# A change to a kernel

A Trainium2 kernel in raw Bass for eight cores. Each change is traced through the code before it is run; then its result is given, and at the end why.

## The reference

~~~python
import numpy as np
import jax
import jax.numpy as jnp
def _softmax(x, axis=-1):
    return jax.nn.softmax(x, axis=axis)
def _gelu(x):
    return jax.nn.gelu(x, approximate=True)
def _silu(x):
    return jax.nn.silu(x)
def _sigmoid(x):
    return jax.nn.sigmoid(x)
def _layernorm(x, axis=-1, eps=1e-5):
    m = jnp.mean(x, axis=axis, keepdims=True)
    v = jnp.var(x, axis=axis, keepdims=True)
    return (x - m) / jnp.sqrt(v + eps)
def _scatter_add(tgt, idx, src, axis=0):
    return tgt.at[idx].add(src)
def _segment_sum(src, seg, n):
    return jax.ops.segment_sum(src, seg, n)
kernel_name = 'mk_seq_postln_d1_jaxref_1024_78b8cc'
def setup_inputs(seed: int = 0):
    np.random.seed(seed)
    _w = jnp.asarray
    def _L0_attn_setup():
        import jax, jax.numpy as jnp
        import numpy as np
        from math import sqrt
        D_MODEL = 1024
        NUM_HEADS = 16
        MASK_VAL = -100000000.0
        def _proj_heads(x, w, h):
            d = w.shape[0] // h
            w = w.reshape(h, d, w.shape[1])
            return jnp.einsum('bsi,hdi->bhsd', x, w)
        key = jax.random.key(seed)
        k1, k2, k3, k4, k5 = jax.random.split(key, 5)
        scale = 1.0 / sqrt(D_MODEL)
        return {'in_features': jax.random.normal(k1, (2, 2048, D_MODEL), dtype=jnp.float32), 'q_proj_weight': jax.random.normal(k2, (D_MODEL, D_MODEL), dtype=jnp.float32) * scale, 'k_proj_weight': jax.random.normal(k3, (D_MODEL, D_MODEL), dtype=jnp.float32) * scale, 'v_proj_weight': jax.random.normal(k4, (D_MODEL, D_MODEL), dtype=jnp.float32) * scale, 'o_proj_weight': jax.random.normal(k5, (D_MODEL, D_MODEL), dtype=jnp.float32) * scale}
    _L0_attn_in = _L0_attn_setup()
    def _L0_ffn_setup():
        import jax, jax.numpy as jnp
        import numpy as np
        DIM = 1024
        def _reference_tuple_inner(x, W_r, W_k, W_v, mu_r, mu_k):
            B, T, C = x.shape
            x_prev = jnp.concatenate([jnp.zeros((B, 1, C), x.dtype), x[:, :-1, :]], axis=1)
            xr = mu_r * x + (1.0 - mu_r) * x_prev
            xk = mu_k * x + (1.0 - mu_k) * x_prev
            r = jax.nn.sigmoid(jnp.einsum('btc,dc->btd', xr, W_r))
            k = jnp.einsum('btc,dc->btd', xk, W_k)
            k_act = jnp.square(jax.nn.relu(k))
            out = r * jnp.einsum('btc,dc->btd', k_act, W_v)
            new_state = x[:, -1, :]
            return (out, new_state)
        key = jax.random.key(seed)
        ks = jax.random.split(key, 6)
        B, T, C = (8, 2048, DIM)
        x = jax.random.normal(ks[0], (B, T, C), dtype=jnp.float32)
        s = 1.0 / np.sqrt(C)
        W_r = jax.random.uniform(ks[1], (C, C), jnp.float32, -s, s)
        W_k = jax.random.uniform(ks[2], (C, C), jnp.float32, -s, s)
        W_v = jax.random.uniform(ks[3], (C, C), jnp.float32, -s, s)
        mu_r = jax.random.uniform(ks[4], (C,), jnp.float32)
        mu_k = jax.random.uniform(ks[5], (C,), jnp.float32)
        return {'x': x, 'W_r': W_r, 'W_k': W_k, 'W_v': W_v, 'mu_r': mu_r, 'mu_k': mu_k}
    _L0_ffn_in = _L0_ffn_setup()
    _d = {
        "L0_attn_in_features": _L0_attn_in["in_features"],
        "L0_attn_q_proj_weight": _L0_attn_in["q_proj_weight"],
        "L0_attn_k_proj_weight": _L0_attn_in["k_proj_weight"],
        "L0_attn_v_proj_weight": _L0_attn_in["v_proj_weight"],
        "L0_attn_o_proj_weight": _L0_attn_in["o_proj_weight"],
        "L0_ffn_W_r": _L0_ffn_in["W_r"],
        "L0_ffn_W_k": _L0_ffn_in["W_k"],
        "L0_ffn_W_v": _L0_ffn_in["W_v"],
        "L0_ffn_mu_r": _L0_ffn_in["mu_r"],
        "L0_ffn_mu_k": _L0_ffn_in["mu_k"],
    }
    _x0 = _d["L0_attn_in_features"]
    _d["L0_attn_in_features"] = jax.random.normal(jax.random.fold_in(jax.random.key(seed), 1), (16, 2048, 1024), dtype=_x0.dtype)
    del _x0
    return _d
def reference(L0_attn_in_features, L0_attn_q_proj_weight, L0_attn_k_proj_weight, L0_attn_v_proj_weight, L0_attn_o_proj_weight, L0_ffn_W_r, L0_ffn_W_k, L0_ffn_W_v, L0_ffn_mu_r, L0_ffn_mu_k):
    def _L0_attn_ref(in_features, q_proj_weight, k_proj_weight, v_proj_weight, o_proj_weight):
        import jax, jax.numpy as jnp
        import numpy as np
        from math import sqrt
        D_MODEL = 1024
        NUM_HEADS = 16
        MASK_VAL = -100000000.0
        def _proj_heads(x, w, h):
            d = w.shape[0] // h
            w = w.reshape(h, d, w.shape[1])
            return jnp.einsum('bsi,hdi->bhsd', x, w)
        h = NUM_HEADS
        b, s, _ = in_features.shape
        q = _proj_heads(in_features, q_proj_weight, h)
        k = _proj_heads(in_features, k_proj_weight, h)
        v = _proj_heads(in_features, v_proj_weight, h)
        d_k = q.shape[-1]
        mask = jnp.triu(jnp.full((s, s), MASK_VAL, dtype=q.dtype), k=1)[None, None]
        scores = jnp.einsum('bhqd,bhkd->bhqk', q, k) / sqrt(d_k) + mask
        attn = jax.nn.softmax(scores, axis=-1)
        out = jnp.einsum('bhqk,bhkd->bhqd', attn, v)
        out = out.transpose(0, 2, 1, 3).reshape(b, s, -1)
        return jnp.einsum('bsv,mv->bsm', out, o_proj_weight)
    def _L0_ffn_ref(x, W_r, W_k, W_v, mu_r, mu_k):
        import jax, jax.numpy as jnp
        import numpy as np
        DIM = 1024
        def _reference_tuple_inner(x, W_r, W_k, W_v, mu_r, mu_k):
            B, T, C = x.shape
            x_prev = jnp.concatenate([jnp.zeros((B, 1, C), x.dtype), x[:, :-1, :]], axis=1)
            xr = mu_r * x + (1.0 - mu_r) * x_prev
            xk = mu_k * x + (1.0 - mu_k) * x_prev
            r = jax.nn.sigmoid(jnp.einsum('btc,dc->btd', xr, W_r))
            k = jnp.einsum('btc,dc->btd', xk, W_k)
            k_act = jnp.square(jax.nn.relu(k))
            out = r * jnp.einsum('btc,dc->btd', k_act, W_v)
            new_state = x[:, -1, :]
            return (out, new_state)
        return _reference_tuple_inner(x, W_r, W_k, W_v, mu_r, mu_k)[0]
    x = L0_attn_in_features
    x = _layernorm(x + _L0_attn_ref(x, L0_attn_q_proj_weight, L0_attn_k_proj_weight, L0_attn_v_proj_weight, L0_attn_o_proj_weight), axis=-1)
    x = _layernorm(x + _L0_ffn_ref(x, L0_ffn_W_r, L0_ffn_W_k, L0_ffn_W_v, L0_ffn_mu_r, L0_ffn_mu_k), axis=-1)
    return x
~~~

## The kernel

This version passes the check below. Parts that the changes do not touch are left out, as marked.

~~~python
import numpy as np
import ml_dtypes
from contextlib import ExitStack
import concourse.bass as bass
import concourse.mybir as mybir
from concourse.bass_utils import run_bass_kernel_spmd
F32 = mybir.dt.float32
BF16 = mybir.dt.bfloat16
I32 = mybir.dt.int32
AF = mybir.ActivationFunctionType
ALU = mybir.AluOpType
SEQS = 2
T = 2048
D = 1024
NCH = 8
SPW = 512
NSP = T // SPW
G = SEQS * NSP
# ... lines 19 to 25 left out
NR = 3
# ... lines 27 to 29 left out
XALT = (1,)
DENSE = 1.75
HALF = DENSE / 2
AGE = 3.0
class Ctr:
    def __init__(self, ctx, nc, name):
        self.h = ctx.enter_context(nc.semaphore(name))
        self.v = 0
    def inc(self, instr, by, when):
        instr.then_inc(self.h, by)
        self.v += by
        return (self, self.v, when)
class Lane:
# ... lines 43 to 47 left out
    def need(self, *toks):
        for t in toks:
            if t is None:
                continue
            c, v, when = t
            self.clock = max(self.clock, when)
            if self.seen.get(c, 0) < v:
                self.e.wait_ge(c.h, v)
                self.seen[c] = v
    def done(self, instr, us=0.0):
        self.clock += us
        return self.c.inc(instr, 1, self.clock + 0.1)
    def dma(self, ctr, instr, us):
        self.clock += 0.6
        return ctr.inc(instr, 16, self.clock + us)
def build_nc():
    nc = bass.Bass("TRN2", target_bir_lowering=False)
    x_h = nc.dram_tensor("x", [SEQS, T, D], F32, kind="ExternalInput").ap()
    xt_h = nc.dram_tensor("xt", [G, 128, NCH * SPW], F32, kind="ExternalInput").ap()
    w_h = {n: nc.dram_tensor(n, [2, 128, NCH * 512], F32, kind="ExternalInput").ap()
# ... lines 68 to 76 stand in the diff
        def sb(name, shape, dt):
            return ctx.enter_context(nc.sbuf_tensor(name, shape, dt))
        def ps(name, cols):
            return ctx.enter_context(nc.psum_tensor(name, [128, cols], F32))
        PE = Lane(nc.tensor, Ctr(ctx, nc, "s_pe"))
        VE = Lane(nc.vector, Ctr(ctx, nc, "s_ve"))
        SE = Lane(nc.scalar, Ctr(ctx, nc, "s_se"))
        GP = Lane(nc.gpsimd, Ctr(ctx, nc, "s_gp"))
        SY = Lane(nc.sync, None)
        ring = [sb(f"ring{i}", [128, NCH * 512], BF16) for i in range(RING)]
        Kt = sb("Kt", [128, NPAIR * T], BF16)
        Vt = sb("Vt", [128, 16 * D], BF16)
        xT_f = sb("xT", [128, NCH * SPW // 2], F32)
        xT_s = xT_f[:].bitcast(BF16)
# ... lines 91 to 106 stand in the diff
        idf = sb("idf_s", [128, 128], F32)
        tri = sb("tri_s", [128, 128], BF16)
        ones = sb("ones", [128, 32], BF16)
        murs = sb("murs", [128, 8], F32)
        muks = sb("muks", [128, 8], F32)
        ln = {key: {n: sb(f"{n}_{key}", [128, w], F32) for n, w in
                    [("stats", 48), ("mv", 8), ("v", 4), ("h", 4), ("y", 4), ("t", 4)]} for key in "ab"}
        S = [ps(f"S{i}", 1024) for i in range(2)]
        PVb = ps("PVb", 512)
# ... lines 116 to 121 stand in the diff
        wlc = [Ctr(ctx, nc, f"wc{i}") for i in range(RING)]
        wlk = Ctr(ctx, nc, "wk")
        wst = [Ctr(ctx, nc, f"ws{i}") for i in range(RING + 2)]
        xsl = [Ctr(ctx, nc, f"xl{i}") for i in range(8)]
        dgs = [Ctr(ctx, nc, f"dg{i}") for i in range(NB)]
# ... lines 127 to 144 stand in the diff
                    bg.pop(i)
                    fn()
                    i = 0
                else:
                    i += 1
        x1l = Vt[:, 0:2 * 520 * NCH].bitcast(F32)
        tml = Kt[:, 8192:8192 + 2 * SPW * NCH].bitcast(F32)
        banks = [DB[0][:], DB[1][:]]
        bank_free = {}
        dn = [0]
        def next_bank():
            return dn[0] % len(banks)
        def dense_bank():
            b = next_bank()
            dn[0] += 1
            PE.need(bank_free.get(b))
# ... lines 161 to 185 stand in the diff
        order = [(st, 0) for st in START]
        for g in range(1, G):
            order += stages(g)
            if g + 1 < G and (g + 1) % NSP == 0:
                order += [("V0", g + 1), ("V1", g + 1)]
        order += [(st, G - 1) for st in ("O", "F", "RV")]
        uses = [w for st, _ in order for w in HALVES[st]]
# ... lines 193 to 251 left out
        def evict(t, dst, src, *frees, relu=False):
            ve = max([VE.clock, t[2]] + [f[2] for f in frees if f]) + 0.74
            se = max([SE.clock, t[2]] + [f[2] for f in frees if f]) + 0.62
            if ve <= se:
                VE.need(t, *frees)
                return VE.done(nc.vector.tensor_scalar(out=dst, in0=src, scalar1=0.0, scalar2=None,
                                                       op0=ALU.max) if relu else
                               nc.vector.tensor_copy(out=dst, in_=src), 0.74)
            SE.need(t, *frees)
            return SE.done(nc.scalar.activation(out=dst, in_=src, func=AF.Relu) if relu else
                           nc.scalar.copy(out=dst, in_=src), 0.62)
        SY.dma(cst, nc.sync.dma_start(out=idf[:], in_=idf_h), 2.0)
        SY.dma(cst, nc.sync.dma_start(out=tri[:], in_=tri_h), 2.0)
# ... lines 265 to 270 stand in the diff
                    cast_at[0] = max(cast_at[0], GP.clock) + 2.0
                    c = slice(1024 * q, 1024 * q + 1024)
                    tok[("xt", g)] = t = GP.dma(xtq[q], GP.e.dma_start(
                        out=xT[g][:, c], in_=xt_h[g][:, c]), cast_at[0] - GP.clock)
                    tok[("xtq", g, 2 * q)] = tok[("xtq", g, 2 * q + 1)] = t
            elif g < G:
                if g in XALT:
                    GP.need(tok[("vfmm", g - 3)] if g > 3 else None)
# ... lines 279 to 286 left out
        def xtile(g, u):
            if g < G - 1:
                return x1[u][:]
            return (xT_f if u < 2 else QO_f[g % 2 ^ 1])[:, D * (u % 2):D * (u % 2) + D]
        def load_x(g, u):
            s, t0 = x_rows(g, u)
# ... lines 293 to 311 left out
        def dense_mm(b, lhs, rhs, cch):
            w = 128 // groups[0]
            for r in range(0, 128, w):
                mi = nc.tensor.matmul(out=b[r:r + w], lhsT=lhs[:, r:r + w], rhs=rhs,
                                      start=(cch == 0), stop=(cch == NCH - 1))
            return mi
        def qk_item(which, g, dch, wn, rel=True):
            c = g % NSP
            def run():
                b = dense_bank()
                if wn < len(START):
                    PE.need(tok[("wq", wn, dch % 4)])
                else:
                    PE.need(have(("w", wn)))
                for cch in range(NCH):
                    if cch == NCH // 2:
                        PE.clock += HALF
                        yield
                    PE.need(tok.get(("xtq", g, cch), have(("xt", g))))
                    o = 1024 * (dch % 4) + 128 * cch
                    mi = dense_mm(banks[b], wtile(wn)[:, o:o + 128], xT[g][:, SPW * cch:SPW * cch + SPW], cch)
                t = PE.done(mi, HALF)
                xt_read(g, t)
                fill(t[2])
                if which == "Q":
                    old = tok.get(("omm", g - 2))
                    dst = QO[g % 2][:, SPW * dch:SPW * dch + SPW]
                else:
                    old = tok.get(("pair_s", g - 1, dch)) if c == 0 else None
                    dst = Kt[:, T * dch + SPW * c:T * dch + SPW * c + SPW]
                bank_free[b] = tok[(which, g, dch)] = evict(t, dst, banks[b], old)
                if dch % 4 == 3 and rel:
                    release_weight(wn, t)
            return run
        def v_item(g, half, u, wn, rel=True):
            i = 4 * (g % NSP) + u
            def run():
                b = dense_bank()
                PE.need(have(("xt", g)), have(("w", wn)) if wn >= len(START) else None)
                for cch in range(NCH):
                    if cch == NCH // 2:
                        PE.clock += HALF
                        yield
                    PE.need(tok.get(("wq", wn, cch // 2)))
                    mi = dense_mm(banks[b], xT[g][:, SPW * cch + 128 * u:SPW * cch + 128 * u + 128],
                                  wtile(wn)[:, 512 * cch:512 * cch + 512], cch)
                t = PE.done(mi, HALF)
                fill(t[2])
                bank_free[b] = tok[("V", g, half, u)] = evict(
                    t, Vt[:, D * i + 512 * half:D * i + 512 * half + 512], banks[b],
                    tok.get(("attn_mm", g - 1)) if g % NSP == 0 else None)
                xt_read(g, t)
                if u == 3 and rel:
                    release_weight(wn, t)
            return run
        def part(g, u):
            return (0, 1, 2, 3) if g < G - 1 else (0, 1) if u < 2 else (2, 3)
# ... lines 369 to 396 left out
        def ln_stats(key, g, u, half, src):
# ... lines 398 to 403 left out
            if seen.count(u) == 2:
                VE.need(t)
                tok[(key, "aggr", g)] = ta = VE.done(nc.vector.bn_aggr(
                    out=ln[key]["mv"][:, 2 * u:2 * u + 2], in_=ln[key]["stats"][:, 12 * u:12 * u + 12]), 0.25)
                if len(seen) == 2 * len(us):
                    later(VE, 3.0, lambda: ln_rstd(key, g, us), ta, first=g == G - 1)
        def ln_apply(key, g, u):
            VE.need(tok[(key, "rstd", g, part(g, u))])
            tok[(key, "x", g, u)] = t = VE.done(nc.vector.tensor_scalar(
                out=xtile(g, u), in0=xtile(g, u), scalar1=ln[key]["mv"][:, 2 * u:2 * u + 1],
# ... lines 414 to 419 stand in the diff
                    pv_unit()
                b = dense_bank()
                if g < G - 1:
                    PE.need(have(("Oall", g)))
                else:
                    PE.need(*[have(("Opair", g, tt)) for tt in range(NPAIR - 1)], tok[("Olast", u)])
                PE.need(have(("w", wn)))
                for cch in range(NCH):
                    if cch == NCH // 2:
                        PE.clock += HALF
                        yield
                    mi = dense_mm(banks[b], QO[g % 2][:, SPW * cch + 128 * u:SPW * cch + 128 * u + 128],
                                  wtile(wn)[:, 512 * cch:512 * cch + 512], cch)
                t = PE.done(mi, HALF)
                fill(t[2])
                VE.need(t, have(("x", g, u)))
                bank_free[b] = tz = VE.done(
                    nc.vector.tensor_tensor(out=xtile(g, u)[:, 512 * half:512 * half + 512],
                                            in0=banks[b], in1=xtile(g, u)[:, 512 * half:512 * half + 512],
                                            op=ALU.add), 0.75)
                later(VE, 0.7, lambda: ln_stats("a", g, u, half, tz), tz)
                if u == 3:
                    release_weight(wn, t)
                    if half == 1:
                        tok[("omm", g)] = t
                        if g == G - 2:
# ... lines 446 to 498 stand in the diff
            v = 128 * us[0]
            c0 = SPW * ch + v
            x1k = x1l[:, 520 * ch + v:520 * ch + v + n + 1]
            tmk = tml[:, SPW * ch + v:SPW * ch + v + n]
# ... lines 503 to 509 stand in the diff
                for u in us:
                    PE.need(have(("a", "x", g, u)))
                    w = 128 * (u - us[0])
                    mi = nc.tensor.transpose(out=banks[b][:, w:w + 128],
                                             in_=xtile(g, u)[:, 128 * ch:128 * ch + 128],
                                             identity=idf[:])
                t = PE.done(mi, 0.11 * len(us))
                fill(t[2])
                bank_free[b] = tc = evict(t, x1k[:, 1:n + 1], banks[b][:, 0:n], tok[("attn_mm", g)])
                def change():
                    GP.need(tc, tok[("edge", g)], tok.get(("x1l", ch)))
                    tok[("x1l", ch)] = tc
                    tt = GP.done(nc.gpsimd.tensor_tensor(
                        out=tmk, in0=x1k[:, 1:n + 1], in1=x1k[:, 0:n], op=ALU.subtract), 0.1 + n / 512)
                    later(VE, 0.1 + n / 750, lambda: mixk(tt), tt, first=True)
                def mixk(tt):
                    VE.need(tt, tok.get(("fmm", g - 1)))
                    tok[("mixed", g, us, ch)] = VE.done(nc.vector.scalar_tensor_tensor(
                        out=xk[:, c0:c0 + n], in0=tmk, scalar=muks[:, ch:ch + 1],
                        in1=x1k[:, 0:n], op0=ALU.mult, op1=ALU.add), 0.1 + n / 750)
                    later(VE, 0.1 + n / 750, mixr, first=True)
                def mixr():
                    VE.need(tok.get(("rmm", g - 1)))
                    tok[("xr", g, us, ch)] = VE.done(nc.vector.scalar_tensor_tensor(
                        out=xr[:, c0:c0 + n], in0=tmk, scalar=murs[:, ch:ch + 1],
                        in1=x1k[:, 0:n], op0=ALU.mult, op1=ALU.add), 0.1 + n / 750)
                later(GP, 0.1 + n / 512, change, tc, first=True)
                yield
            return run
        def f_item(g, kch, us, wn):
            n = 128 * len(us)
            v = 128 * us[0]
            def run():
# ... lines 543 to 550 stand in the diff
                        PE.clock += HALF * n / 512
                        yield
                    o = 1024 * (kch % 4) + 128 * cch
                    mi = dense_mm(banks[b][:, 0:n], wtile(wn)[:, o:o + 128],
                                  xk[:, SPW * cch + v:SPW * cch + v + n], cch)
# ... lines 556 to 563 stand in the diff
                if kch % 4 == 3 and us[-1] == 3:
                    release_weight(wn, t)
                    if kch == 7:
                        tok[("fmm", g)] = t
            return run
        rn = [0]
        def rv_item(g, half, u, wr_n, wv_n):
            def run_r():
                b = dense_bank()
# ... lines 573 to 580 stand in the diff
                        PE.clock += HALF
                        yield
                    mi = dense_mm(banks[b], xr[:, SPW * cch + 128 * u:SPW * cch + 128 * u + 128],
# ... lines 584 to 590 stand in the diff
                    release_weight(wr_n, t)
                    if half == 1:
                        tok[("rmm", g)] = t
            def run_v():
                b = dense_bank()
                n = tok[("rn", g, half, u)]
                for kch in range(NCH):
                    PE.need(tok[("kact", g, part(g, u), kch)])
                PE.need(have(("w", wv_n)))
                for cch in range(NCH):
                    if cch == NCH // 2:
                        PE.clock += HALF
                        yield
                    mi = dense_mm(banks[b], kact[:, SPW * cch + 128 * u:SPW * cch + 128 * u + 128],
                                  wtile(wv_n)[:, 512 * cch:512 * cch + 512], cch)
                t = PE.done(mi, HALF)
                fill(t[2])
                VE.need(t, tok[("tanh", n)])
                bank_free[b] = tg = VE.done(nc.vector.scalar_tensor_tensor(
# ... lines 610 to 616 stand in the diff
                                                       in1=xh, op0=ALU.mult, op1=ALU.add), 0.77)
                    later(VE, 0.7, lambda: ln_stats("b", g, u, half, tw), tw)
                later(VE, 0.7, resid, tg)
                if u == 3:
                    release_weight(wv_n, t)
                    if half == 1:
                        tok[("vfmm", g)] = t
                        if g + 3 in XALT:
                            later(GP, 0.5, lambda: load_xt(g + 3), t)
            return [run_r, run_v]
        def store(g, u):
            s, t0 = x_rows(g, u)
            SY.need(tok[("b", "x", g, u)])
            tok[("ystore", g, u)] = ty = SY.dma(
                ysem[u], SY.e.dma_start(out=y_h[s, t0:t0 + 128, :], in_=xtile(g, u)), 5.0)
# ... lines 632 to 636 left out
        def s_unit(g, t, js):
            unit = []
            for j in js:
                d = j - 4 * (g % NSP)
                q0 = 128 * d if d > 0 else 0
# ... lines 642 to 646 left out
                for hh in range(2):
                    r = slice(64 * hh, 64 * hh + 64)
                    mi = nc.tensor.matmul(
# ... lines 650 to 666 left out
            def mask():
                k0 = unit[0][3]
# ... lines 669 to 676 left out
        def pv_unit():
            unit = pend.pop(0)
            for (g, t, j, k, d, q0, ts) in unit:
                first, last = j == 0, j == 4 * (g % NSP) + 3
# ... lines 681 to 691 left out
            for (g, t, j, k, d, q0, ts) in unit:
                first, last = j == 0, j == 4 * (g % NSP) + 3
                PE.need(tok.get("denfree") if first else None, ready)
                p0 = 1024 * (k % NP)
                if (g, t) == (G - 1, NPAIR - 1):
                    for r in range(0, 128, 32):
                        h0 = 512 * (r // 64)
                        mi = nc.tensor.matmul(out=DEN[r:r + 32, q0:SPW], lhsT=ones[:],
# ... lines 700 to 756 left out
                tok[("O", n)] = to = GP.done(nc.gpsimd.tensor_tensor(
                    out=QO[g % 2][:, SPW * t:SPW * t + SPW], in0=u_s[i][:], in1=rb[b][:],
                    op=ALU.mult), 1.35)
# ... lines 760 to 763 left out
        def attn_items(g):
            out = []
            c = g % NSP
            for t in range(NPAIR):
                for j in range(0, 4 * c + 4, 2):
                    n = sum((1 if jj < 4 * c else (4 * c + 4 - jj) / 4) for jj in (j, j + 1))
                    def run(t=t, j=j):
                        unit = s_unit(g, t, (j, j + 1))
                        pend.append(unit)
                        if len(pend) > LAG:
                            pv_unit()
                    def starts(t=t, j=j):
# ... lines 776 to 779 left out
                        at = [tok[key][2] for key in [("exp", k - 2)] + own if key in tok]
# ... lines 781 to 793 left out
        def dense_items(st, g):
            wn = [take_weight() for _ in HALVES[st]]
            def at(*keys):
                def starts():
                    return max([tok[k][2] if k in tok else PE.clock + 4.0 for k in keys]
                               + [t[2] for t in [bank_free.get(next_bank())] if t])
                return starts
            if st[0] in ("Q", "K"):
                h = int(st[1])
                def free(dch):
# ... lines 804 to 809 left out
                return [(DENSE, free(dch), qk_item(st[0], g, dch, wn[0]))
                        for dch in range(4 * h, 4 * h + 4)]
            if st[0] == "V":
                return [(DENSE, at(("w", wn[0]), ("xt", g)), v_item(g, int(st[1]), u, wn[0]))
                        for u in range(4)]
            if st == "O":
# ... lines 816 to 826 stand in the diff
                for u in range(4):
                    r, v = rv_item(g, h, u, wn[2 * h], wn[2 * h + 1])
                    out += [(DENSE, at(("w", wn[2 * h])), r), (DENSE, at(("w", wn[2 * h + 1])), v)]
            return out
        def last_items():
            g = G - 1
            for i in range(4):
                banks.append(S[i // 2][:, 512 * (i % 2):512 * (i % 2) + 512])
# ... lines 835 to 844 left out
            def rv(us):
# ... lines 846 to 848 left out
        def merge(att, den, halves=False):
# ... lines 850 to 854 left out
            while ia < len(att) or idn < len(den) or part_done:
                if ia == len(att):
                    turn = False
                elif not part_done and idn == len(den):
                    turn = True
                else:
                    wa = max(0.0, att[ia][1]() - PE.clock)
                    wd = 0.0 if part_done else max(0.0, den[idn][1]() - PE.clock)
                    turn = owed <= 0.0
                    if wa > wd + 0.3:
                        turn = False
                    elif wd > wa + 0.3:
                        turn = True
# ... lines 868 to 893 left out
        held = {st: take_weight() for st in START}
        def first_items(st, g):
            h = int(st[1])
            if st[0] == "V":
                return [(DENSE, at_once, v_item(g, h, u, held[st], rel=False)) for u in range(4)]
            return [(DENSE, at_once, qk_item(st[0], g, 4 * h + q, held[st], rel=g == 1)) for q in range(4)]
# ... lines 900 to 905 stand in the diff
            lists = {key: iter(dense_items(*key)) for key in stages(g)}
            merge(attn_items(g), [next(lists[key]) for key in items_of(g)], halves=g % NSP == NSP - 1)
            if g + 1 < G and (g + 1) % NSP == 0:
                while pend:
                    pv_unit()
                merge([], dense_items("V0", g + 1) + dense_items("V1", g + 1))
        while pend:
# ... lines 913 to 919 stand in the diff
    return nc
_NC_CACHE = {}
def _get_nc():
    if "nc" not in _NC_CACHE:
        _NC_CACHE["nc"] = build_nc()
# ... lines 925 to 933 left out
def kernel(L0_attn_in_features, L0_attn_q_proj_weight, L0_attn_k_proj_weight,
# ... lines 935 to 937 left out
    ws = {
# ... lines 939 to 943 left out
        "wkf": _wt_layout(L0_ffn_W_k),
        "wvf": _w_layout(L0_ffn_W_v),
    }
    mur = np.ascontiguousarray(np.asarray(L0_ffn_mu_r, np.float32).reshape(8, 128).T)
    muk = np.ascontiguousarray(np.asarray(L0_ffn_mu_k, np.float32).reshape(8, 128).T)
# ... lines 949 to 954 stand in the diff
    nc = _get_nc()
    in_maps = []
    for i in range(8):
        xi = x[2 * i:2 * i + 2]
        xt = np.ascontiguousarray(
# ... lines 960 to 967 left out
~~~

## The check

Each version is built for the chip and then run in the instruction-level simulator with its race detector on. The run must end, and the outputs must be finite and agree with the reference within bounds. A version can fail by a data race, a semaphore race, a deadlock, NaN or inf, wrong values, a read of memory that it has not written, or a refusal by the build. The simulator fills memory that was never written with NaN and refuses most reads of bytes that still belong to an earlier tile. The race detector takes semaphore waits and drains, with what follows from them, as order. Queue order serves between TensorE's matmuls and transposes, except in the row-tile case below; on another engine it does not order a compute instruction's write after an earlier compute instruction's read, whatever the distance. It also counts as data races, when nothing orders them, two engines on one PSUM bank and 32-partition quadrant, reads included; two matmuls from different row tiles of one tiling mode into one bank and quadrant; and two Pool instructions in which different Q7 cores both read or both write the same 16 partitions, the cores being counted from each operand's start partition. A wait on an engine's compute instruction covers its earlier compute instructions. Most reads of SBUF or PSUM bytes last written under another tensor's name are refused, padding included.

## Change 1, to the kernel above

~~~diff
--- before.py
+++ after.py
@@ -68,9 +68,12 @@
            for n in WNAMES}
     mur_h = nc.dram_tensor("mur", [128, 8], F32, kind="ExternalInput").ap()
     muk_h = nc.dram_tensor("muk", [128, 8], F32, kind="ExternalInput").ap()
+    murb_h = nc.dram_tensor("murb", [128, D], F32, kind="ExternalInput").ap()
+    mukb_h = nc.dram_tensor("mukb", [128, D], F32, kind="ExternalInput").ap()
     idf_h = nc.dram_tensor("idf", [128, 128], F32, kind="ExternalInput").ap()
     tri_h = nc.dram_tensor("tri", [128, 128], BF16, kind="ExternalInput").ap()
     y_h = nc.dram_tensor("y", [SEQS, T, D], F32, kind="ExternalOutput").ap()
+    lrow = nc.dram_tensor("lrow", [1, D], F32, kind="Internal").ap()
     wscr = nc.dram_tensor("wscr", [14, 128, NCH * 512], BF16, kind="Internal").ap()
     ctx = ExitStack()
     with ctx:
@@ -91,16 +94,22 @@
         QO_f = [sb(f"QO{i}", [128, NPAIR * SPW // 2], F32) for i in range(2)]
         QO = [q[:].bitcast(BF16) for q in QO_f]
         P = sb("P", [128, NP * 1024], BF16)
-        kact = sb("kact", [128, NCH * SPW], BF16)
-        xT = [kact[:] if g in XALT else xT_s for g in range(G)]
+        kact_f = sb("kact", [128, NCH * SPW // 2], F32)
+        kact = kact_f[:].bitcast(BF16)
+        xT = [kact if g in XALT else xT_s for g in range(G)]
         x1 = [sb(f"x1_{i}", [128, D], F32) for i in range(4)]
-        x1c = [sb(f"x1c{i}", [128, SPW + 1], F32) for i in range(2)]
         lastc = sb("lastc", [128, NCH], F32)
-        tmp = [sb(f"tmp{i}", [128, SPW], F32) for i in range(2)]
         xr = sb("xr", [128, NCH * SPW], BF16)
         xk = sb("xk", [128, NCH * SPW], BF16)
-        krelu = [sb(f"krelu{i}", [128, SPW], F32) for i in range(2)]
-        rbuf = [sb(f"rbuf{i}", [128, 512], F32) for i in range(NR)]
+        krelu_f = sb("krelu", [128, 2 * SPW], F32)
+        krelu = [krelu_f[:, SPW * i:SPW * i + SPW] for i in range(2)]
+        rbuf_f = sb("rbuf", [128, NR * 512], F32)
+        rbuf = [rbuf_f[:, 512 * i:512 * i + 512] for i in range(NR)]
+        dif = [kact_f[:, 0:D], rbuf_f[:, 0:D]]
+        xkt = [kact[:, 2 * D:3 * D], rbuf_f[:, D:D + D // 2].bitcast(BF16)]
+        xrt = kact[:, 3 * D:4 * D]
+        mukb = sb("mukb_s", [128, D], F32)
+        murb = sb("murb_s", [128, D], F32)
         rec = [sb(f"rec{i}", [128, 256], F32) for i in range(NB)]
         rb = [sb(f"rb{i}", [128, 512], F32) for i in range(NB)]
         u_s = [sb(f"u_s{i}", [128, 512], F32) for i in range(NU)]
@@ -116,6 +125,11 @@
         DEN = ps("DEN", 512)
         DB = [ps(f"DB{i}", 512) for i in range(2)]
         cst = Ctr(ctx, nc, "cst")
+        mus = Ctr(ctx, nc, "mus")
+        shs = [Ctr(ctx, nc, f"sh{i}") for i in range(2)]
+        xks = [Ctr(ctx, nc, f"xks{i}") for i in range(2)]
+        xrs = Ctr(ctx, nc, "xrs")
+        lrs = Ctr(ctx, nc, "lrs")
         xts = [Ctr(ctx, nc, f"xts{i}") for i in range(2)]
         xtq = [Ctr(ctx, nc, f"xq{i}") for i in range(4)]
         wlq = [[Ctr(ctx, nc, f"wq{i}_{q}") for q in range(4)] for i in range(6)]
@@ -127,18 +141,24 @@
         ysem = [Ctr(ctx, nc, f"ys{i}") for i in range(4)]
         tok = {}
         bg = []
-        def later(lane, us, fn, *needs, first=False):
-            piece = (lane, us, max([0.0] + [t[2] for t in needs if t]), fn, first)
+        def later(lane, us, fn, *needs, first=False, keys=()):
+            piece = (lane, us, max([0.0] + [t[2] for t in needs if t]), fn, first, keys)
             at = sum(p[4] for p in bg) if first else len(bg)
             bg.insert(at, piece)
+        def queue_next():
+            for i, piece in enumerate(bg):
+                if all(key in tok for key in piece[5]):
+                    return bg.pop(i)[3]()
+            raise AssertionError("pieces wait for each other")
         def have(key):
             while key not in tok:
-                bg.pop(0)[3]()
+                queue_next()
             return tok[key]
         def fill(until):
             i = 0
             while i < len(bg):
-                lane, us, at, fn, first = bg[i]
+                lane, us, at, fn, first, keys = bg[i]
+                at = max([at] + [tok[key][2] if key in tok else float("inf") for key in keys])
                 if first or at < until - AGE:
                     us = 0.0
                 if max(lane.clock, at) + us <= until + 0.3:
@@ -161,25 +181,23 @@
             return b
         HALVES = {"K0": [("wk", 0)], "K1": [("wk", 1)], "Q0": [("wq", 0)], "Q1": [("wq", 1)],
                   "V0": [("wv", 0)], "V1": [("wv", 1)], "O": [("wo", 0), ("wo", 1)],
-                  "F": [("wkf", 0), ("wkf", 1)], "T": [],
+                  "F": [("wkf", 0), ("wkf", 1)],
                   "RV": [("wr", 0), ("wvf", 0), ("wr", 1), ("wvf", 1)]}
         def items_of(g):
             r, p, n = g - 2, g - 1, g + 1
             def of(span, text):
                 return [(st, span) for st in text.split()]
-            def pairs(ts, side):
-                return [it for two in zip(ts, side) for it in two] + ts[len(side):] + side[len(ts):]
             f, rv = (of(r, "F " * 8), of(r, "RV " * 16)) if r >= 0 else ([], [])
-            o, t = of(p, "O " * 8), of(p, "T " * 8)
+            o = of(p, "O " * 8)
             k0, k1, q0, q1, v0, v1 = [of(n, st * 4) for st in ("K0 ", "K1 ", "Q0 ", "Q1 ", "V0 ", "V1 ")]
             own_k, own_q, own_v = [of(g, st * 4) for st in ("K1 ", "Q1 ", "V1 ")]
             if n == G:
-                return f + rv + own_q + o + pairs(t, own_k + own_v) + of(p, "F " * 8 + "RV " * 16)
+                return own_q + f + rv + own_k + o + own_v + of(p, "F " * 8 + "RV " * 16)
             if n % NSP == 0:
-                return f + own_q + rv + own_k + own_v + o + q0[:2] + pairs(t, q0[2:] + q1) + k0 + k1
+                return own_q + f + rv + own_k + own_v + o + q0 + q1 + k0 + k1
             if n % NSP == NSP - 1:
-                return f + rv + k0 + o + q0 + t[:2] + v0[:1] + t[2:4] + v0[1:2] + t[4:] + v0[2:]
-            return f + rv + k0 + k1 + o + q0 + q1 + pairs(t, v0 + v1)
+                return f + rv + k0 + o + q0 + v0
+            return f + rv + k0 + k1 + o + q0 + q1 + v0 + v1
         def stages(g):
             return list(dict.fromkeys(items_of(g)))
         START = ["Q1", "K1", "K0", "Q0", "V0", "V1"]
@@ -265,6 +283,9 @@
         SY.dma(cst, nc.sync.dma_start(out=murs[:], in_=mur_h), 2.0)
         consts = SY.dma(cst, nc.sync.dma_start(out=muks[:], in_=muk_h), 2.0)
         ready = VE.done(nc.vector.memset(ones[:], 1.0))
+        def load_mu():
+            SY.dma(mus, SY.e.dma_start(out=mukb[:], in_=mukb_h), 5.0)
+            return SY.dma(mus, SY.e.dma_start(out=murb[:], in_=murb_h), 5.0)
         def load_xt(g):
             if g == 0:
                 for q in range(4):
@@ -414,6 +435,13 @@
                 scalar2=ln[key]["y"][:, u:u + 1], op0=ALU.subtract, op1=ALU.mult), 0.82)
             if key == "b":
                 later(SY, 0.6, lambda: store(g, u), t)
+            elif g < G - 1:
+                n = 4 * g + u
+                keys = [("dfree", n - 2)] if n > 1 else []
+                keys += [("lrow", g - 1)] if u == 0 and g % NSP else []
+                keys += [("a", "x", g, u - 1)] if u else []
+                keys += [("rfree", k) for k in range(max(0, rn[0] - NR), rn[0])]
+                later(SY, 1.8, lambda: shift(g, u), t, keys=keys)
         def o_item(g, half, u, wn):
             def run():
                 while any(blk[0] == g for unit in pend for blk in unit):
@@ -446,53 +474,70 @@
                             for uu in range(2, 4):
                                 later(SY, 0.6, lambda uu=uu: load_x(g + 1, uu), t)
             return run
-        tn = [0]
         fn = [0]
-        def t_item(g, ch, us):
-            n = 128 * len(us)
-            c0 = SPW * ch + 128 * us[0]
-            def run():
-                i = tn[0]
-                tn[0] += 1
-                k = i % 2
-                if ch == 0 and us[0] == 0 and g % NSP == 0:
-                    GP.need(tok[("mix", i - 1)] if i else None)
-                    tok[("lastc", g)] = GP.done(nc.gpsimd.memset(lastc[:], 0.0), 0.1)
-                b = dense_bank()
-                for u in us:
-                    PE.need(have(("a", "x", g, u)))
-                    v = 128 * (u - us[0])
-                    mi = nc.tensor.transpose(out=banks[b][:, v:v + 128],
-                                             in_=xtile(g, u)[:, 128 * ch:128 * ch + 128],
-                                             identity=idf[:])
-                t = PE.done(mi, 0.11 * len(us))
-                fill(t[2])
-                bank_free[b] = tc = evict(t, x1c[k][:, 1:n + 1], banks[b][:, 0:n],
-                                          have(("mix", i - 2)) if i > 1 else None)
-                def change():
-                    GP.need(tc, tok.get(("lastc", g)))
-                    t0 = GP.done(nc.gpsimd.tensor_copy(out=x1c[k][:, 0:1], in_=lastc[:, ch:ch + 1]), 0.25)
-                    GP.need(t0)
-                    GP.done(nc.gpsimd.tensor_copy(out=lastc[:, ch:ch + 1],
-                                                  in_=x1c[k][:, n:n + 1]), 0.35)
-                    tt = GP.done(nc.gpsimd.tensor_tensor(
-                        out=tmp[k][:, 0:n], in0=x1c[k][:, 1:n + 1], in1=x1c[k][:, 0:n],
-                        op=ALU.subtract), 0.1 + n / 512)
-                    later(VE, 0.1 + n / 750, lambda: mixk(tt), tt)
-                def mixk(tt):
-                    VE.need(tt, tok.get(("fmm", g - 1)))
-                    tok[("mixed", g, us, ch)] = VE.done(nc.vector.scalar_tensor_tensor(
-                        out=xk[:, c0:c0 + n], in0=tmp[k][:, 0:n], scalar=muks[:, ch:ch + 1],
-                        in1=x1c[k][:, 0:n], op0=ALU.mult, op1=ALU.add), 0.1 + n / 750)
-                    later(VE, 0.1 + n / 750, mixr)
-                def mixr():
-                    VE.need(tok.get(("rmm", g - 1)))
-                    tok[("xr", g, us, ch)] = tok[("mix", i)] = VE.done(nc.vector.scalar_tensor_tensor(
-                        out=xr[:, c0:c0 + n], in0=tmp[k][:, 0:n], scalar=murs[:, ch:ch + 1],
-                        in1=x1c[k][:, 0:n], op0=ALU.mult, op1=ALU.add), 0.1 + n / 750)
-                later(GP, 0.7 + n / 512, change, tc)
-                yield
-            return run
+        def mixed_keys(g, us):
+            return [("xkt", g, u) for u in us] if g < G - 1 else [("mixed", g, us, ch) for ch in range(NCH)]
+        def shift(g, u):
+            b = u % 2
+            n = 4 * g + u
+            free = [tok.get(("dfree", n - 2)), tok[("a", "x", g, u)], tok.get(("vfmm", g - 1)), tok[("xtmm", 1)]]
+            free += [tok[("rfree", k)] for k in range(max(0, rn[0] - NR), rn[0])]
+            SY.need(*free)
+            src, dst = x1[u], dif[b]
+            edge = None
+            if u:
+                SY.dma(shs[b], SY.e.dma_start(out=dst[0:1, :], in_=x1[u - 1][127:128, :]), 3.0)
+            elif g % NSP:
+                SY.need(tok[("lrow", g - 1)])
+                SY.dma(shs[b], SY.e.dma_start(out=dst[0:1, :], in_=lrow), 3.0)
+            else:
+                GP.need(*free)
+                edge = GP.done(nc.gpsimd.memset(dst[0:1, :], 0.0), 0.8)
+            SY.dma(shs[b], SY.e.dma_start(out=dst[1:113, :], in_=src[0:112, :]), 3.0)
+            t = SY.dma(shs[b], SY.e.dma_start(out=dst[113:128, :], in_=src[112:127, :]), 3.0)
+            if u == 3:
+                tok[("lrow", g)] = SY.dma(lrs, SY.e.dma_start(out=lrow, in_=src[127:128, :]), 3.0)
+                if g == G - 2:
+                    later(SY, 0.6, last_column, tok[("lrow", g)])
+            later(GP, 2.2, lambda: differ(g, u, b, t, edge), t)
+        def last_column():
+            SY.need(tok[("lrow", G - 2)])
+            with nc.allow_non_contiguous_dma(reason="one token"):
+                tok["lastc"] = SY.dma(lrs, SY.e.dma_start(
+                    out=lastc[:], in_=lrow.rearrange("o (c p) -> p (o c)", p=128)), 4.0)
+        def differ(g, u, b, t, edge):
+            GP.need(t, edge, tok[("a", "x", g, u)])
+            td = GP.done(nc.gpsimd.tensor_tensor(out=dif[b], in0=dif[b], in1=x1[u][:],
+                                                 op=ALU.subtract), 2.2)
+            n = 4 * g + u
+            later(VE, 1.5, lambda: mixk(g, u, b, td), td, keys=[("xkt", *divmod(n - 2, 4))] if n > 1 else [])
+        def mixk(g, u, b, td):
+            n = 4 * g + u
+            VE.need(td, mu_in, tok.get(("xkt", *divmod(n - 2, 4))), tok.get("tt"), tok.get(("vfmm", g - 1)), tok[("xtmm", 1)],
+                    tok.get(("square", fn[0] - 1)), tok.get(("square", fn[0] - 2)))
+            VE.need(VE.done(nc.vector.tensor_tensor(out=krelu_f[:], in0=dif[b], in1=mukb[:],
+                                                    op=ALU.mult), 1.15))
+            tok["tt"] = t = VE.done(nc.vector.tensor_tensor(out=xkt[b], in0=krelu_f[:], in1=x1[u][:],
+                                                            op=ALU.add), 1.15)
+            def turn():
+                SY.need(t, tok.get(("fmm", g - 1)))
+                tok[("xkt", g, u)] = SY.dma(xks[b], SY.e.dma_start_transpose(
+                    out=xk[:].rearrange("p (c w) -> p c w", w=SPW)[:, :, 128 * u:128 * u + 128],
+                    in_=xkt[b]), 4.0)
+            later(SY, 0.6, turn, t)
+            later(VE, 1.5, lambda: mixr(g, u, b), t, keys=[("xrt", *divmod(n - 1, 4))] if n else [])
+        def mixr(g, u, b):
+            n = 4 * g + u
+            VE.need(tok.get(("xrt", *divmod(n - 1, 4))))
+            VE.need(VE.done(nc.vector.tensor_tensor(out=dif[b], in0=dif[b], in1=murb[:], op=ALU.mult), 1.15))
+            tok[("dfree", n)] = t = VE.done(nc.vector.tensor_tensor(out=xrt, in0=dif[b], in1=x1[u][:],
+                                                                    op=ALU.add), 1.15)
+            def turn():
+                SY.need(t, tok.get(("rmm", g - 1)))
+                tok[("xrt", g, u)] = SY.dma(xrs, SY.e.dma_start_transpose(
+                    out=xr[:].rearrange("p (c w) -> p c w", w=SPW)[:, :, 128 * u:128 * u + 128],
+                    in_=xrt), 4.0)
+            later(SY, 0.6, turn, t)
         def t_last(ch, us):
             g = G - 1
             n = 128 * len(us)
@@ -503,7 +548,7 @@
             def run():
                 b = dense_bank()
                 if ("edge", g) not in tok:
-                    GP.need(tok[("mix", tn[0] - 1)], tok[("attn_mm", g)])
+                    GP.need(have("lastc"), tok[("attn_mm", g)])
                     tok[("edge", g)] = GP.done(nc.gpsimd.tensor_copy(
                         out=x1l.rearrange("p (c w) -> p c w", w=520)[:, :, 0:1],
                         in_=lastc[:].rearrange("p (c o) -> p c o", o=1)), 0.3)
@@ -543,8 +588,10 @@
                 i = fn[0]
                 fn[0] += 1
                 b = dense_bank()
-                for ch in range(NCH):
-                    PE.need(have(("mixed", g, us, ch)))
+                for key in mixed_keys(g, us):
+                    PE.need(have(key))
+                for u in us:
+                    have(("xrt", min(g, G - 2), u))
                 PE.need(have(("w", wn)))
                 for cch in range(NCH):
                     if cch == NCH // 2:
@@ -556,8 +603,9 @@
                 t = PE.done(mi, HALF * n / 512)
                 fill(t[2])
                 bank_free[b] = tr = evict(t, krelu[i % 2][:, 0:n], banks[b][:, 0:n],
-                                          tok[("square", i - 2)] if i > 1 else None, relu=True)
-                GP.need(tr, tok.get(("vfmm", g - 1)), tok[("xtmm", g + 1)] if g + 1 in XALT else None)
+                                          tok[("square", i - 2)] if i > 1 else None, tok["tt"], relu=True)
+                GP.need(tr, tok.get(("vfmm", g - 1)),
+                        *[tok[(key, min(g, G - 2), u)] for key in ("xkt", "xrt") for u in range(4)])
                 tok[("kact", g, us, kch)] = tok[("square", i)] = GP.done(nc.gpsimd.tensor_tensor(
                     out=kact[:, SPW * kch + v:SPW * kch + v + n], in0=krelu[i % 2][:, 0:n],
                     in1=krelu[i % 2][:, 0:n], op=ALU.mult), 0.1 + n / 512)
@@ -573,8 +621,8 @@
                 n = rn[0]
                 rn[0] += 1
                 tok[("rn", g, half, u)] = n
-                for ch in range(NCH):
-                    PE.need(have(("xr", g, part(g, u), ch)))
+                for key in [("xrt", g, u)] if g < G - 1 else [("xr", g, part(g, u), ch) for ch in range(NCH)]:
+                    PE.need(have(key))
                 PE.need(have(("w", wr_n)))
                 for cch in range(NCH):
                     if cch == NCH // 2:
@@ -584,7 +632,7 @@
                                   wtile(wr_n)[:, 512 * cch:512 * cch + 512], cch)
                 t = PE.done(mi, HALF)
                 fill(t[2])
-                SE.need(t, have(("rfree", n - NR)) if n >= NR else None)
+                SE.need(t, have(("rfree", n - NR)) if n >= NR else None, tok.get(("dfree", 4 * min(g, G - 2) + 3)))
                 bank_free[b] = tok[("tanh", n)] = SE.done(nc.scalar.activation(
                     out=rbuf[n % NR][:], in_=banks[b], func=AF.Tanh, scale=0.5), 0.6)
                 if u == 3:
@@ -610,7 +658,7 @@
                     out=rbuf[n % NR][:], in0=rbuf[n % NR][:], scalar=1.0, in1=banks[b],
                     op0=ALU.add, op1=ALU.mult), 0.77)
                 def resid():
-                    VE.need(tg)
+                    VE.need(tg, tok.get(("lrow", g)) if u == 3 else None)
                     xh = xtile(g, u)[:, 512 * half:512 * half + 512]
                     tok[("rfree", n)] = tw = VE.done(
                         nc.vector.scalar_tensor_tensor(out=xh, in0=rbuf[n % NR][:], scalar=0.5,
@@ -816,11 +864,8 @@
                 return [(DENSE, at(("w", wn[h]), ("Oall", g), ("x", g, u)), o_item(g, h, u, wn[h]))
                         for u in range(4) for h in range(2)]
             us = part(g, 0)
-            if st == "T":
-                return [(0.7, lambda: at(("a", "x", g, 3), *([("mix", tn[0] - 2)] if tn[0] > 1 else []))(),
-                         t_item(g, ch, us)) for ch in range(NCH)]
             if st == "F":
-                return [(DENSE, at(("w", wn[kch // 4]), *[("mixed", g, us, ch) for ch in range(NCH)]),
+                return [(DENSE, at(("w", wn[kch // 4]), *mixed_keys(g, us)),
                          f_item(g, kch, us, wn[kch // 4])) for kch in range(NCH)]
             out = []
             for h in range(2):
@@ -900,6 +945,7 @@
         merge([], [it for st in START for it in first_items(st, 0)])
         for u in range(4):
             load_x(0, u)
+        mu_in = load_mu()
         merge(attn_items(0), [it for st in START for it in first_items(st, 1)])
         tok[("fmm", -1)] = tok[("rmm", -1)] = tok[("xtmm", 1)]
         for g in range(1, G):
@@ -913,7 +959,7 @@
             pv_unit()
         merge([], [(DENSE, at_once, it) for it in last_items()])
         while bg:
-            bg.pop(0)[3]()
+            queue_next()
         for yy in ysem:
             nc.sync.wait_ge(yy.h, yy.v)
             nc.tensor.wait_ge(yy.h, yy.v)
@@ -949,6 +995,8 @@
     tri = np.triu(np.ones((128, 128), dtype=np.float32)).astype(ml_dtypes.bfloat16)
     consts = {
         "mur": mur, "muk": muk,
+        "murb": np.ascontiguousarray(np.broadcast_to(np.asarray(L0_ffn_mu_r, np.float32), (128, D))),
+        "mukb": np.ascontiguousarray(np.broadcast_to(np.asarray(L0_ffn_mu_k, np.float32), (128, D))),
         "idf": np.eye(128, dtype=np.float32),
         "tri": tri,
     }
~~~

### Trace

1. The hunks, in order.
 - Inputs `murb`, `mukb` [128, 1024] F32 and Internal DRAM `lrow` [1, 1024] are added.
 - `kact` becomes a BF16 view of `kact_f`. `x1c` and `tmp` go. `krelu` and `rbuf` become slices of `krelu_f` and `rbuf_f`. `dif`, `xkt`, `xrt` alias `kact_f` and `rbuf_f`. `mukb_s`, `murb_s` are new.
 - Counters `mus`, `shs`, `xks`, `xrs`, `lrs` are added.
 - `later` takes `keys`, and `queue_next` and `fill` respect them.
 - Stage `T` is removed and `items_of` reordered.
 - `load_mu` loads the mu rows.
 - `ln_apply` queues `shift` for g < 7.
 - `t_item` is replaced by `shift`, `last_column`, `differ`, `mixk`, `mixr` and DMA transposes into `xk`, `xr`.
 - `t_last`, `f_item`, `run_r` and `resid` change their waits, and `dense_items` drops `T` and changes the keys of the `F` items' `starts`.
 - The host passes broadcast mu arrays.

2. Views and space. `kact_f` is [128, 2048] F32, 8192 bytes. `dif[0]` takes F32 columns 0:1024, which are BF16 0:2048; `xkt[0]` takes BF16 2048:3072 and `xrt` 3072:4096. They are disjoint and fill it exactly. `rbuf_f` has 1536 F32 columns: `dif[1]` is 0:1024, `xkt[1]` is 1024:1536 viewed as 1024 BF16. Removed bytes are 2·513·4 + 2·512·4 = 8200; added are 2·4096 = 8192, so space does not grow. Every alias keeps one tensor name.

3. Shift, first trip g=0, u=0. `edge` is a Pool memset of row 0 to zero. The DMAs put `src[0:112]` into rows 1:113 and `src[112:127]` into 113:128; 1+112+15 = 128 rows, all written. For u=1, row 0 comes from `x1[0][127:128]`. For g=1, u=0 it comes from `lrow`, written at g=0, u=3. For g=4, the new sequence, it is zero again. So after `shift`, `dif[b]` row p holds x1 of token p-1, the previous token.

4. Are the DMA semaphores sound? `shs[0]` at g=0, u=0 reaches 32, and `differ` waits 32, the full count. The next user of `shs[0]` is n=2, whose SP queue waits `dfree` 0, which follows `differ` 0. No increment of n=2 can fill the wait of n=0. `xks[b]` is reused after `mixk` waited for `xkt` n-2, and `xrs` after `mixr` waited for `xrt` n-1. Both close in the same way.

5. `lrow` reuse. The reader in shift(1,0) counts on `shs[0]`; the writer in shift(1,3) comes after `dfree` 5, which comes after `mixr` waited for `xrt` 4, hence after `differ` 4. Shift(4,0) skips the wait on `lrow` 3, but `VE.need(tg, tok.get(("lrow", g)) if u == 3 else None)` puts it before the final residual of g=3, and O of g=4 and its `a` normalisation follow on Vector. Ordered.

6. Aliases against the old users. Could `kact` be overwritten while V matmuls of g-1 read it? `shift` waits `vfmm` g-1, and `mixk` waits it too. Could Pool squares overwrite `dif[0]`, `xkt` or `xrt` early? `f_item` makes Pool wait all four `xkt` and `xrt`; each `xrt` follows the last read of its `dif`. For `rbuf`, `shift` waits the last three `rfree`, and the tanh write waits `dfree` 4g+3, while its PE token follows the `xkt` waits of F. `krelu_f` writes wait `tt` and the two latest squares; the relu write waits `tt`. No unordered pair appears here.

7. Vector neighbours. In `mixk`, the outer `VE.need(VE.done(...))` waits for the product before the add reads `krelu_f`. That also puts the product's read of `dif[b]` before the `mixr` write. `mixr` waits for its own product likewise. For x1, the residual write of tile u follows tanh, which follows PE's wait on `xrt`, which follows the last `mixr` read. The DMA reads of row 127 for the next tile are covered by F's wait on all four `xkt`.

8. Transposes. Input is BF16 [128, 1024]; output is `xk` viewed [128, 8, 128] at token columns 128u. Both streams are issued from SP, so the Trainium skill's corruption between two transposing streams does not apply; SP (HWDGE), a 2-byte dtype and an SBUF destination meet its DMA-transpose constraints.

9. Removed waits. `mix` and `lastc` pairs guarded `x1c`, `tmp` and `lastc`, the first two of which no longer exist. `t_last` waits `have("lastc")`; `last_column` is queued by shift(6,3) and waits `lrow` 6. The transposed read gives lastc[p, c] = row[128c+p], matching the channel chunks. Keys: `have(("xrt", ...))` runs queued pieces whose keys depend only on earlier n, so no cycle shows.

10. Arithmetic. The reference wants xk = mu·x + (1-mu)·x_prev. The old `t_item` formed x - x_prev on Pool, then `mult` by mu and `add` of `x1c[k][:, 0:n]`, which is x_prev: correct. Now `differ` is `in0=dif[b], in1=x1[u][:], op=ALU.subtract`, giving x_prev - x. `mixk` multiplies by `mukb` and adds `in1=x1[u][:]`: mu·(x_prev - x) + x = (1-mu)·x + mu·x_prev. Does the host pass 1-mu or swap operands? It passes `np.broadcast_to(np.asarray(L0_ffn_mu_k, np.float32), (128, D))`, plain mu; `murb` likewise. `t_last` still uses plain mu with x - x_prev and adds x_prev, which is right for g=7 only. The two paths share the same weights, so no weight layout can absorb the difference.

11. Size of the error. mu is uniform in [0, 1]. At token 0, mu = 0.2 gives 0.8·x instead of 0.2·x. The right and wrong mixtures have variance about 2/3 and covariance about 1/3, correlation 0.5. k has variance about 0.22, k_act·W_v a deviation near 0.16, and r near 0.5 gives an FFN term near 0.08. The two versions differ by about that much, roughly 7 per cent of a normalised output near 1, well above BF16 rounding. All values stay finite.

12. Weighing. The buffers, semaphores and transposes close on printed lines. The swapped mixing coefficients are certain on every schedule and hit seven of eight spans on each core. The forecast is wrong values; the remaining doubt is the width of the bounds, which is not printed.

Verdict before the run: it gives wrong values (chance of passing: 7 in 100).

### Result

The version gave wrong values.

~~~text
output 0 (16, 2048, 1024): relative error 8.057e-02 (under 2e-2 is asked for); farthest at (8, 1340, 83): 0.6556843519210815 for -0.035495176911354065
~~~

## Trying a fix

Step 10 found this fault. The message's 8.057e-02 against 2e-2 fits step 11's 7 per cent, and (8, 1340, 83) is token 1340 of a first sequence, in span g=2, one of the seven that `mixk` and `mixr` mix. `mukb` and `murb` must hold 1-mu.

~~~diff
--- before.py
+++ after.py
@@ -996,6 +996,6 @@
     consts = {
         "mur": mur, "muk": muk,
-        "murb": np.ascontiguousarray(np.broadcast_to(np.asarray(L0_ffn_mu_r, np.float32), (128, D))),
-        "mukb": np.ascontiguousarray(np.broadcast_to(np.asarray(L0_ffn_mu_k, np.float32), (128, D))),
+        "murb": np.ascontiguousarray(np.broadcast_to(1.0 - np.asarray(L0_ffn_mu_r, np.float32), (128, D))),
+        "mukb": np.ascontiguousarray(np.broadcast_to(1.0 - np.asarray(L0_ffn_mu_k, np.float32), (128, D))),
         "idf": np.eye(128, dtype=np.float32),
         "tri": tri,
~~~

With 1-mu in the rows, `(x_prev - x) * (1 - mu) + x` equals mu·x + (1-mu)·x_prev, for both xk and xr. The arrays stay F32 [128, 1024]. `murs` and `muks` keep plain mu, which `t_last` needs for g=7. No instruction, wait or byte of space changes. The remaining risk is a second value fault, such as a transposed block order, hidden under the first; the size of the error, close to the estimate, speaks against one. Chance of passing: 94 in 100.

The patched version passed the check.

The run confirms that swapped coefficients were the whole failure in the simulator; the patched version was not run on a chip. The patch cures the fault on the host and gives up no overlap and no part of the change. Swapping the operands in `differ` alone would not do: the adds would then need x_prev, which `dif[b]` no longer holds. `mixk` and `mixr` in the cause are the new outer functions; `t_last` has its own of those names.

## Why change 1 failed

The interpolation can be written in these two ways, among others: add the new value back with weight 1-mu on the reversed difference, or add the previous value back with weight mu on the direct one. The reference's `mu_k * x + (1.0 - mu_k) * x_prev` fixes which weight goes with which. Before the change one formula of the second form served every span, so plain mu was right throughout. A chip would compute the same wrong mixture, since no timing enters.

The trace in hindsight. The forecast was right. Step 10 decided it, by writing out both formulas and checking the host's arrays. The counts of steps 2 and 3 and the correlation of step 11 hold when recounted. The size of the error in step 11 was an estimate, and the run came close to it. Step 9 says that the keys of the queued pieces depend only on earlier n. That is not so of `shift`, which is also keyed on `("rfree", k)`, counted in uses of `rbuf` and set by the residual pieces. It still shows no cycle: `items_of` puts RV of the previous span before O of this one, so every such residual piece is already queued, or queued by an item already issued, when `shift` is. The result settles the one open doubt, the width of the bounds. The patched version passes with the aliasing, transposes and semaphores of steps 2 to 9 unchanged, which agrees with their closing in the simulator and settles nothing about a chip.

To carry over. When a change reverses the operands of a difference or changes the term added back in an interpolation, expand the new expression and check the coefficient supplied, on the host or on the chip, wherever the new path runs. With plain mu right before, reversing the difference alone calls for -mu, changing the term added back alone calls for mu-1, and doing both, as here, calls for 1-mu.
